# Time-mixing numerator split between the scalar engine and GpSimd, with time-mixing and expert-tile buffers sharing SBUF

A Trainium2 kernel in raw Bass, reviewed for correctness before it was run.

## The reference

~~~python
import numpy as np
import jax
import jax.numpy as jnp
def _softmax(x, axis=-1):
    return jax.nn.softmax(x, axis=axis)
def _gelu(x):
    return jax.nn.gelu(x, approximate=True)
def _silu(x):
    return jax.nn.silu(x)
def _sigmoid(x):
    return jax.nn.sigmoid(x)
def _layernorm(x, axis=-1, eps=1e-05):
    m = jnp.mean(x, axis=axis, keepdims=True)
    v = jnp.var(x, axis=axis, keepdims=True)
    return (x - m) / jnp.sqrt(v + eps)
def _scatter_add(tgt, idx, src, axis=0):
    return tgt.at[idx].add(src)
def _segment_sum(src, seg, n):
    return jax.ops.segment_sum(src, seg, n)
kernel_name = 'mk_perceiver_d1_seqx_r8_d2a0ea'
def setup_inputs(seed: int=0):
    np.random.seed(seed)
    _w = jnp.asarray
    def _rec_inputs():
        import jax
        import jax.numpy as jnp
        _rk = jax.random.key(seed)
        x = -0.0003929 + 0.9999 * jax.random.normal(jax.random.fold_in(_rk, 1), (128, 32, 128), jnp.float32)
        _lenS = 32 - jax.random.randint(jax.random.fold_in(_rk, 7), (128,), 0, max(1, 32 // 4) + 1, jnp.int32)
        _lenS2 = 257 - jax.random.randint(jax.random.fold_in(_rk, 8), (128,), 0, max(1, 257 // 4) + 1, jnp.int32)
        _ctx_768P = jax.random.normal(jax.random.fold_in(_rk, 11), (128, 16, 96), jnp.float32)
        _ctx_768c = jax.random.dirichlet(jax.random.fold_in(_rk, 511), 0.3 * jnp.ones((16,), jnp.float32), (128, 257))
        _ctx_768t = jnp.einsum('bsk,bkd->bsd', _ctx_768c, _ctx_768P)
        _ctx_768t = _ctx_768t * jax.lax.rsqrt(jnp.mean(jnp.square(_ctx_768t)) + 1e-12) * 0.953939
        ctx_768 = -0.00055796 + 0.999787 * (_ctx_768t + 0.3 * jax.random.normal(jax.random.fold_in(_rk, 611), (128, 257, 96), jnp.float32))
        return (x, ctx_768)
    x, ctx_768 = _rec_inputs()
    def _L0_xattn_setup():
        import jax, jax.numpy as jnp
        import numpy as np
        HEADS = 16
        DIM_HEAD = 64
        SCALE = DIM_HEAD ** (-0.5)
        key = jax.random.key(seed)
        ks = jax.random.split(key, 6)
        B, N, C = (4, 512, 128)
        M, Cc = (64, 96)
        inner = HEADS * DIM_HEAD
        s = lambda d: d ** (-0.5)
        return {'x': jax.random.normal(ks[0], (B, N, C), jnp.float32), 'context': jax.random.normal(ks[1], (B, M, Cc), jnp.float32), 'Wq': jax.random.normal(ks[2], (C, inner), jnp.float32) * s(C), 'Wk': jax.random.normal(ks[3], (Cc, inner), jnp.float32) * s(Cc), 'Wv': jax.random.normal(ks[4], (Cc, inner), jnp.float32) * s(Cc), 'Wo': jax.random.normal(ks[5], (inner, C), jnp.float32) * s(inner), 'bo': jnp.zeros((C,), jnp.float32)}
    _L0_xattn_all = _L0_xattn_setup()
    _L0_xattn_in = {k: v for k, v in _L0_xattn_all.items() if k in ('Wq', 'Wk', 'Wv', 'Wo', 'bo')}
    del _L0_xattn_all
    def _L0_attn_setup():
        import jax, jax.numpy as jnp
        import numpy as np
        B, T, C, H = (4, 256, 128, 16)
        D = C // H
        def _wkv_parallel(k, v, exp_w, exp_u):
            Tn = k.shape[1]
            exp_k = jnp.exp(k)
            exp_ek_v = exp_k * v
            t_idx = jnp.arange(Tn, dtype=k.dtype)
            log_alpha = jnp.log(exp_w)
            alpha_pow = jnp.exp(t_idx[None, :, None, None] * log_alpha)
            alpha_next_pow = alpha_pow * exp_w
            f_a = exp_ek_v / alpha_next_pow
            f_b = exp_k.sum(-1, keepdims=True) / alpha_next_pow
            cs_a = jnp.cumsum(f_a, axis=1)
            cs_b = jnp.cumsum(f_b, axis=1)
            zero_a = jnp.zeros_like(cs_a[:, :1])
            zero_b = jnp.zeros_like(cs_b[:, :1])
            excl_a = jnp.concatenate([zero_a, cs_a[:, :-1]], axis=1)
            excl_b = jnp.concatenate([zero_b, cs_b[:, :-1]], axis=1)
            state_a = jnp.nan_to_num(alpha_pow * excl_a, nan=0.0, posinf=0.0)
            state_b = jnp.nan_to_num(alpha_pow * excl_b, nan=0.0, posinf=0.0)
            exp_u_k = exp_u * exp_k
            num = state_a + exp_u_k * v
            den = jnp.maximum(state_b + exp_u_k.sum(-1, keepdims=True), 1e-06)
            return num / den
        key = jax.random.key(seed)
        ks = jax.random.split(key, 10)
        s = 1.0 / np.sqrt(C)
        return {'x': jax.random.normal(ks[0], (B, T, C), jnp.float32), 'mix_k': jax.random.uniform(ks[1], (1, 1, C), jnp.float32), 'mix_v': jax.random.uniform(ks[2], (1, 1, C), jnp.float32), 'mix_r': jax.random.uniform(ks[3], (1, 1, C), jnp.float32), 'W_key': jax.random.normal(ks[4], (C, C), jnp.float32) * s, 'W_value': jax.random.normal(ks[5], (C, C), jnp.float32) * s, 'W_receptance': jax.random.normal(ks[6], (C, C), jnp.float32) * s, 'W_output': jax.random.normal(ks[7], (C, C), jnp.float32) * s, 'time_decay': jax.random.normal(ks[8], (H,), jnp.float32) - 5.0, 'time_first': jax.random.normal(ks[9], (H,), jnp.float32)}
    _L0_attn_all = _L0_attn_setup()
    _L0_attn_in = {k: v for k, v in _L0_attn_all.items() if k in ('mix_k', 'mix_v', 'mix_r', 'W_key', 'W_value', 'W_receptance', 'W_output', 'time_decay', 'time_first')}
    del _L0_attn_all
    def _L0_ffn_setup():
        import jax, jax.numpy as jnp
        import numpy as np
        D_MODEL, D_FF, N_EXP = (128, 512, 8)
        key = jax.random.key(seed)
        ks = jax.random.split(key, 8)
        s = lambda fan_in: 1.0 / np.sqrt(fan_in)
        x = jax.random.normal(ks[0], (4, 256, D_MODEL), dtype=jnp.float32)
        Wr = jax.random.uniform(ks[1], (N_EXP, D_MODEL), jnp.float32, -s(D_MODEL), s(D_MODEL))
        br = jax.random.uniform(ks[2], (N_EXP,), jnp.float32, -s(D_MODEL), s(D_MODEL))
        W1 = jax.random.uniform(ks[3], (N_EXP, D_FF, D_MODEL), jnp.float32, -s(D_MODEL), s(D_MODEL))
        b1 = jax.random.uniform(ks[4], (N_EXP, D_FF), jnp.float32, -s(D_MODEL), s(D_MODEL))
        W2 = jax.random.uniform(ks[5], (N_EXP, D_MODEL, D_FF), jnp.float32, -s(D_FF), s(D_FF))
        b2 = jax.random.uniform(ks[6], (N_EXP, D_MODEL), jnp.float32, -s(D_FF), s(D_FF))
        return {'x': x, 'Wr': Wr, 'br': br, 'W1': W1, 'b1': b1, 'W2': W2, 'b2': b2}
    _L0_ffn_all = _L0_ffn_setup()
    _L0_ffn_in = {k: v for k, v in _L0_ffn_all.items() if k in ('Wr', 'br', 'W1', 'b1', 'W2', 'b2')}
    del _L0_ffn_all
    return {'x': x, 'ctx_768': ctx_768, 'L0_xattn_Wq': _L0_xattn_in['Wq'], 'L0_xattn_Wk': _L0_xattn_in['Wk'], 'L0_xattn_Wv': _L0_xattn_in['Wv'], 'L0_xattn_Wo': _L0_xattn_in['Wo'], 'L0_xattn_bo': _L0_xattn_in['bo'], 'L0_attn_mix_k': _L0_attn_in['mix_k'], 'L0_attn_mix_v': _L0_attn_in['mix_v'], 'L0_attn_mix_r': _L0_attn_in['mix_r'], 'L0_attn_W_key': _L0_attn_in['W_key'], 'L0_attn_W_value': _L0_attn_in['W_value'], 'L0_attn_W_receptance': _L0_attn_in['W_receptance'], 'L0_attn_W_output': _L0_attn_in['W_output'], 'L0_attn_time_decay': _L0_attn_in['time_decay'], 'L0_attn_time_first': _L0_attn_in['time_first'], 'L0_ffn_Wr': _L0_ffn_in['Wr'], 'L0_ffn_br': _L0_ffn_in['br'], 'L0_ffn_W1': _L0_ffn_in['W1'], 'L0_ffn_b1': _L0_ffn_in['b1'], 'L0_ffn_W2': _L0_ffn_in['W2'], 'L0_ffn_b2': _L0_ffn_in['b2']}
def reference(x, ctx_768, L0_xattn_Wq, L0_xattn_Wk, L0_xattn_Wv, L0_xattn_Wo, L0_xattn_bo, L0_attn_mix_k, L0_attn_mix_v, L0_attn_mix_r, L0_attn_W_key, L0_attn_W_value, L0_attn_W_receptance, L0_attn_W_output, L0_attn_time_decay, L0_attn_time_first, L0_ffn_Wr, L0_ffn_br, L0_ffn_W1, L0_ffn_b1, L0_ffn_W2, L0_ffn_b2):
    import jax
    import jax.numpy as jnp
    def _L0_xattn_ref(x, context, Wq, Wk, Wv, Wo, bo):
        import jax, jax.numpy as jnp
        import numpy as np
        HEADS = 16
        DIM_HEAD = 64
        SCALE = DIM_HEAD ** (-0.5)
        B, N, _ = x.shape
        M = context.shape[1]
        q = (x @ Wq).reshape(B, N, HEADS, DIM_HEAD).transpose(0, 2, 1, 3)
        k = (context @ Wk).reshape(B, M, HEADS, DIM_HEAD).transpose(0, 2, 1, 3)
        v = (context @ Wv).reshape(B, M, HEADS, DIM_HEAD).transpose(0, 2, 1, 3)
        dots = jnp.einsum('bhnd,bhmd->bhnm', q, k) * SCALE
        attn = jax.nn.softmax(dots, axis=-1)
        out = jnp.einsum('bhnm,bhmd->bhnd', attn, v)
        out = out.transpose(0, 2, 1, 3).reshape(B, N, HEADS * DIM_HEAD)
        return out @ Wo + bo
    def _L0_attn_ref(x, mix_k, mix_v, mix_r, W_key, W_value, W_receptance, W_output, time_decay, time_first):
        import jax, jax.numpy as jnp
        import numpy as np
        B, T, C, H = (4, 256, 128, 16)
        D = C // H
        def _wkv_parallel(k, v, exp_w, exp_u):
            Tn = k.shape[1]
            exp_k = jnp.exp(k)
            exp_ek_v = exp_k * v
            t_idx = jnp.arange(Tn, dtype=k.dtype)
            log_alpha = jnp.log(exp_w)
            alpha_pow = jnp.exp(t_idx[None, :, None, None] * log_alpha)
            alpha_next_pow = alpha_pow * exp_w
            f_a = exp_ek_v / alpha_next_pow
            f_b = exp_k.sum(-1, keepdims=True) / alpha_next_pow
            cs_a = jnp.cumsum(f_a, axis=1)
            cs_b = jnp.cumsum(f_b, axis=1)
            zero_a = jnp.zeros_like(cs_a[:, :1])
            zero_b = jnp.zeros_like(cs_b[:, :1])
            excl_a = jnp.concatenate([zero_a, cs_a[:, :-1]], axis=1)
            excl_b = jnp.concatenate([zero_b, cs_b[:, :-1]], axis=1)
            state_a = jnp.nan_to_num(alpha_pow * excl_a, nan=0.0, posinf=0.0)
            state_b = jnp.nan_to_num(alpha_pow * excl_b, nan=0.0, posinf=0.0)
            exp_u_k = exp_u * exp_k
            num = state_a + exp_u_k * v
            den = jnp.maximum(state_b + exp_u_k.sum(-1, keepdims=True), 1e-06)
            return num / den
        Bn, Tn, Cn = x.shape
        x_prev = jnp.pad(x, ((0, 0), (1, 0), (0, 0)))[:, :-1]
        k = (x * mix_k + x_prev * (1.0 - mix_k)) @ W_key.T
        v = (x * mix_v + x_prev * (1.0 - mix_v)) @ W_value.T
        r = jax.nn.sigmoid((x * mix_r + x_prev * (1.0 - mix_r)) @ W_receptance.T)
        k4 = k.reshape(Bn, Tn, H, D)
        v4 = v.reshape(Bn, Tn, H, D)
        exp_w = jnp.exp(-jnp.exp(time_decay)).reshape(1, 1, H, 1)
        exp_u = jnp.exp(time_first).reshape(1, 1, H, 1)
        wkv = _wkv_parallel(k4, v4, exp_w, exp_u).reshape(Bn, Tn, Cn)
        return r * wkv @ W_output.T
    def _L0_ffn_ref(x, Wr, br, W1, b1, W2, b2):
        import jax, jax.numpy as jnp
        import numpy as np
        D_MODEL, D_FF, N_EXP = (128, 512, 8)
        B, S, D = x.shape
        xf = x.reshape(-1, D)
        logits = xf @ Wr.T + br
        expert_idx = jnp.argmax(logits, axis=-1)
        h = jax.nn.relu(jnp.einsum('td,efd->etf', xf, W1) + b1[:, None, :])
        y = jnp.einsum('etf,edf->etd', h, W2) + b2[:, None, :]
        out = y[expert_idx, jnp.arange(xf.shape[0])]
        return out.reshape(B, S, D)
    x = x + _L0_xattn_ref(_layernorm(x, axis=-1), ctx_768, L0_xattn_Wq, L0_xattn_Wk, L0_xattn_Wv, L0_xattn_Wo, L0_xattn_bo)
    x = x + _L0_attn_ref(_layernorm(x, axis=-1), L0_attn_mix_k, L0_attn_mix_v, L0_attn_mix_r, L0_attn_W_key, L0_attn_W_value, L0_attn_W_receptance, L0_attn_W_output, L0_attn_time_decay, L0_attn_time_first)
    x = x + _L0_ffn_ref(_layernorm(x, axis=-1), L0_ffn_Wr, L0_ffn_br, L0_ffn_W1, L0_ffn_b1, L0_ffn_W2, L0_ffn_b2)
    return x
_drawn_inputs = setup_inputs
def setup_inputs(seed=0):
    import zlib
    import numpy as np
    out = dict(_drawn_inputs(seed))
    spreads = {'L0_xattn_bo': (0.0, 0.1)}
    factors = {'L0_attn_mix_k': 3.364,
     'L0_attn_mix_v': 2.957,
     'L0_attn_mix_r': 3.138,
     'L0_attn_time_decay': 7.86,
     'L0_attn_time_first': 2.749,
     'L0_ffn_b1': 3.193}
    for name, (base, spread) in spreads.items():
        noise = np.random.default_rng([zlib.crc32(name.encode()), seed]).standard_normal(out[name].shape)
        drawn = base * np.exp(spread * noise) if base else spread * noise
        out[name] = jnp.asarray(drawn.astype(out[name].dtype))
    for name, factor in factors.items():
        out[name] = (out[name] * factor).astype(out[name].dtype)
    return out
~~~

## The kernel before

This version passed the check below.

Parts that the change does not touch are left out, as marked.

~~~python
from contextlib import ExitStack
import concourse.bass as bass
from concourse import mybir
ALU = mybir.AluOpType
ACT = mybir.ActivationFunctionType
AX = mybir.AxisListType
F32 = mybir.dt.float32
F16 = mybir.dt.float16
I32 = mybir.dt.int32
U32 = mybir.dt.uint32
P = 128
EPS = 1e-5
FMAX = 3.4028234663852886e38
def wait(eng, sem, value):
    if isinstance(value, int) and value <= 0:
        return
    eng.wait_ge(sem, value)
class Chain:
    def __init__(self, eng, sem):
        self.eng, self.sem, self.base, self.count = eng, sem, 0, 0
    def at(self, base):
        self.base, self.count = base, 0
# ... lines 23 to 29 left out
def perceiver_layer_kernel(nc, x, ctx, Wq, Wk, Wv, Wo, bo, mix_k, mix_v, mix_r, W_key, W_value,
                           W_rec, W_out, decay, first, Wr, br, W1, b1, W2, b2, out):
    B, N, C = x.shape
    _, M, CC = ctx.shape
    HD = Wq.shape[1]
    H = 16
    D = HD // H
    SCALE = float(D) ** -0.5
    TOK = B * N
    G = TOK // P
    GB = P // N
    QT = H * N // P
    Q = H * N
    MC = M // P
    LAST = M - 1
    assert M == MC * P + 1 and Q == 512
    NP2 = 2
    CH = 8
    CT = G // CH
    SEQ = CT * GB
    T = CT * P
    E = Wr.shape[0]
    FF = W1.shape[1]
    FC = FF // P
    HS = C // H
    R3 = 3
    LR = R3 * QT
    RW = C + 3
    NT = G + E
    UN = 4
    NV = UN + 3
    NK = NT // UN + 2
    FAR = 1 << 20
    top = ExitStack()
    def sb(name, shape, dt=F32):
        return top.enter_context(nc.sbuf_tensor(name, shape, dt))
    def sem(name):
        return top.enter_context(nc.semaphore(name))
    with top:
        bank = [top.enter_context(nc.psum_tensor(f"bank{i}", [P, 512], F32)) for i in range(8)]
        R = sb("R", [P, G, RW])
        X = R[:, :, 0:C]
# ... lines 72 to 131 left out
        s_elo = sem("s_elo")
        s_left = sem("s_left")
        s_L12 = sem("s_L12")
        s_T = sem("s_T")
        s_Th = sem("s_Th")
        s_Tl = sem("s_Tl")
        s_PV = sem("s_PV")
        s_Oh = sem("s_Oh")
        s_Ol = sem("s_Ol")
        s_y = sem("s_y")
        s_res = sem("s_res")
        s_w2 = sem("s_w2")
        s_w2T = sem("s_w2T")
        s_w2Tc = sem("s_w2Tc")
        s_tab = sem("s_tab")
        s_texp = sem("s_texp")
        s_tdve = sem("s_tdve")
        s_m = {n: sem("m_" + n) for n in ("w", "zero", "xn", "xT", "xc", "k", "v", "r", "ek", "er", "er1", "sum", "esum", "dx", "mdx", "xm",
                                          "ekv", "fab", "cs", "st", "rec", "o", "y", "res", "ch")}
        s_w3 = sem("s_w3")
        s_w3r = sem("s_w3r")
        s_w3T = sem("s_w3T")
        s_w3h = sem("s_w3h")
        s_w3l = sem("s_w3l")
        s_small = sem("s_small")
        s_smallT = sem("s_smallT")
        s_ftab = sem("s_ftab")
        s_fill = sem("s_fill")
        s_row = sem("s_row")
        s_hot = sem("s_hot")
        s_cnt = sem("s_cnt")
        s_pos = sem("s_pos")
        s_te = sem("s_te")
        s_sorted = sem("s_sorted")
        s_route = sem("s_route")
        s_f = {n: sem("f_" + n) for n in ("xn", "xT", "xc", "lg", "rt")}
        s_xs = [sem(f"s_xs{u}") for u in range(4)]
        s_store = [sem(f"s_store{u}") for u in range(4)]
        s_t = {n: sem("t_" + n) for n in ("xn", "xT", "xh", "xl", "h", "hr", "hh", "hl", "y", "yb", "out")}
        block = top.enter_context(nc.Block())
        arena = ExitStack()
        def asb(name, shape, dt=F32):
            return arena.enter_context(nc.sbuf_tensor(name, shape, dt))
# ... lines 175 to 188 left out
        Z = asb("Z", [LR, NP2, GB, QT, CC], F16)
        MP = M + 1
# ... lines 191 to 199 left out
        Th = asb("Th", [P, NP2, MC, Q], F16)
        Tl = asb("Tl", [P, NP2, MC, Q], F16)
        L12 = asb("L12", [LR, NP2, P], F16)
        Oh = asb("Oh", [CC, NP2, H, P], F16)
        Ol = asb("Ol", [CC, NP2, H, P], F16)
        warena = ExitStack()
        wq_r = warena.enter_context(nc.sbuf_tensor("wq_r", [P, HD], F32))
        wk_r = warena.enter_context(nc.sbuf_tensor("wk_r", [CC, HD], F32))
        wv_r = warena.enter_context(nc.sbuf_tensor("wv_r", [CC, HD], F32))
        wo_r = warena.enter_context(nc.sbuf_tensor("wo_r", [P, H // 2, C], F32))
        wqT = warena.enter_context(nc.sbuf_tensor("wqT", [P, H // 2, P], F32))
        wkT = warena.enter_context(nc.sbuf_tensor("wkT", [P, H // 2, CC], F32))
        wvT = warena.enter_context(nc.sbuf_tensor("wvT", [P, H // 2, CC], F32))
        warena.close()
        arena.close()
        late = ExitStack()
        def lsb(name, shape, dt=F32):
            return late.enter_context(nc.sbuf_tensor(name, shape, dt))
        xT33 = lsb("xT33", [P, 2, SEQ, N + 1])
        dx = lsb("dx", [P, T])
        mdx = lsb("mdx", [P, 2, T])
        xm = lsb("xm", [P, 2, 2, T])
        ek = lsb("ek", [P, 2, T])
        er = lsb("er", [P, 2, T])
        er1 = lsb("er1", [P, 2, T])
        esum = lsb("esum", [P, 2, T])
        ekv = lsb("ekv", [P, 2, T])
        fab = lsb("fab", [P, 2, T])
        cs = lsb("cs", [P, 2, SEQ, N + 1])
        sraw = lsb("sraw", [P, 2, T])
        scl = lsb("scl", [P, 2, T])
        sst = lsb("sst", [P, 2, T])
        num = lsb("num", [P, 2, T])
        den = lsb("den", [P, T])
        rec = lsb("rec", [P, 2, T])
        oT = lsb("oT", [P, T])
        w1r = lsb("w1r", [P, E, FC, C])
        w2fr = lsb("w2fr", [P, E, FF])
        W1h = lsb("W1h", [P, E, FF], F16)
        W1l = lsb("W1l", [P, E, FF], F16)
        W2h = lsb("W2h", [P, E, FF], F16)
        W2l = lsb("W2l", [P, E, FF], F16)
        wrr = lsb("wrr", [E, C])
        wrT = lsb("wrT", [P, E])
        brb = lsb("brb", [P, E])
        b1r = lsb("b1r", [E * FC, P])
        b1T = lsb("b1T", [P, E * FC])
        b2b = lsb("b2b", [P, E, C + 1])
        desc = lsb("desc", [P, E])
        tri = lsb("tri", [P, P], F16)
        onesh = lsb("onesh", [P, P], F16)
        onesr = lsb("onesr", [P, G])
        kk = lsb("kk", [P, E, G])
        ti = lsb("ti", [P, NT, E])
        fill = lsb("fill", [P, RW])
        x3T = lsb("x3T", [P, 2, T])
        lg = lsb("lg", [P, G, E])
        eq = lsb("eq", [P, G, E])
        wt = lsb("wt", [P, G, E])
        hot = lsb("hot", [P, G, E], F16)
        mx = lsb("mx", [P, G])
        cnt = lsb("cnt", [P, G, E])
        run = lsb("run", [P, G, E])
        before = lsb("before", [P, G, E])
        slot = lsb("slot", [P, G, E])
        gt = lsb("gt", [P, E, G])
        tiles = lsb("tiles", [P, E])
        ends = lsb("ends", [P, E])
        offs = lsb("offs", [P, E])
        ge = lsb("ge", [P, NT, E])
        te = lsb("te", [P, NT])
        tep = lsb("tep", [P, UN * NK + NV])
        pkf = lsb("pkf", [P, NK])
        pk = lsb("pk", [P, NK], I32)
        posf = lsb("posf", [P, G])
        pos = lsb("pos", [P, G], U32)
        xs = lsb("xs", [P, UN, RW])
        xsn = lsb("xsn", [P, 2, C])
        xsh = lsb("xsh", [P, 2, P], F16)
        xsl = lsb("xsl", [P, 2, P], F16)
        hr = lsb("hr", [P, 2, FC, P])
        hh = lsb("hh", [P, UN, FC, P], F16)
        hl = lsb("hl", [P, UN, FC, P], F16)
        yb = lsb("yb", [P, UN, C + 1])
        yout = lsb("yout", [P, UN, C])
        idx = lsb("idx", [P, UN], U32)
        late.close()
        bankh = [b[:, :].bitcast(F16) for b in bank]
        zdram = nc.dram_tensor("last_rows", [R3, B, CC], F16, kind="Internal").ap()
        SB = (0, 1, 2, 0)
        xt_dram = x.rearrange("(g b) n c -> (b n) g c", b=GB)
        out_rows = out.rearrange("b n c -> (b n) c")
        sorted_rows = nc.dram_tensor("sorted_rows", [NT * P, RW], F32, kind="Internal").ap()
        ctx_main = ctx[:, 0:MC * P, :].rearrange("b (p s) c -> p b s c", s=MC)
        col = lambda a: a.rearrange("a b c -> c (a b)")
        def heads(buf, k):
            return buf[:, :, :].rearrange("p (q two) c -> p two q c", two=2)[:, k % 2, 4 * (k // 2):4 * (k // 2) + 4, :]
        def where(it, j):
            return 8 * it + j, 2 * it + j // GB, j % GB, (j // GB) % NP2
        def pe_ctxT(n, s8, s4):
            wait(nc.tensor, s_clo, n + 1)
            wait(nc.tensor, s_cT, n)
            wait(nc.tensor, s_L12, n - 2)
            for half, src in enumerate((chi, clo)):
# ... lines 304 to 317 left out
        QB = (0, 1, 6, 0)
        def pe_q(k, c, tok, b=3, free=None):
            wait(nc.tensor, s_ql, k if free is None else free)
            for hh in range(QT):
                h = QT * c + hh
                for k, (w, a) in enumerate(((Ahi, x1h), (Ahi, x1l), (Alo, x1h))):
                    last = nc.tensor.matmul(bank[b][0:CC, hh * P:(hh + 1) * P], w[:, h, :], a[:, tok],
                                            start=(k == 0), stop=(k == 2))
            last.then_inc(s_q, 1)
# ... lines 327 to 389 left out
        def act_step(it, j):
            n, g, jj, gp = where(it, j)
            if exists(n - 1):
                wait(nc.scalar, s_PV, n - 2)
                for c in range(MC):
                    wait(nc.scalar, s_T, MC * (n - 1) + c + 1)
                    nc.scalar.activation(Th[:, n_par(j - 1), c, :], bank[4 + c][:, :], ACT.Copy).then_inc(s_Th, 1)
            for t in range(QT):
                if exists(n + 1):
# ... lines 399 to 406 left out
            if exists(n - 1):
# ... lines 408 to 410 left out
                nc.scalar.activation(Oh[:, ((j - 1) // GB) % NP2, :, ((j - 1) % GB) * N:((j - 1) % GB + 1) * N],
                                     bank[6][0:CC, :].rearrange("p (h t) -> p h t", h=H), ACT.Copy).then_inc(s_Oh, 1)
        def q_view(buf, par, c):
            return buf[:, par, :, c * P:(c + 1) * P].rearrange("p b (h t) -> p h b t", h=QT)
        def act_q(k, par, c, b=3):
            wait(nc.scalar, s_q, k + 1)
            wait(nc.scalar, s_S, QT * (k - c) - QT * GB)
            nc.scalar.activation(q_view(qh, par, c), bank[b][0:CC, :].rearrange("p (h b t) -> p h b t", h=QT, b=GB),
                                 ACT.Copy).then_inc(s_qh, 1)
        def dve_q(k, par, c, b=3):
            wait(nc.vector, s_qh, k + 1)
            nc.vector.tensor_tensor(q_view(ql, par, c), bank[b][0:CC, :].rearrange("p (h b t) -> p h b t", h=QT, b=GB),
                                    q_view(qh, par, c), ALU.subtract).then_inc(s_ql, 1)
        def dve_step(it, j):
# ... lines 425 to 451 left out
            if jj == 1 and exists(g - 1, G):
                wait(nc.vector, s_y, g)
                tile = X[:, bass.ds(g - 1, 1), :].rearrange("p o c -> p (o c)")
                nc.vector.tensor_tensor(tile, tile, bank[7][:, 512 - C:512], ALU.add).then_inc(s_res, 1)
            if exists(n - 1):
                wait(nc.vector, s_Oh, n)
# ... lines 458 to 525 left out
        LS = G + 6 + 5
# ... lines 527 to 538 left out
        def dve_rstd(chain, phase):
            nc.vector.tensor_tensor(varp[:, :], varp[:, :], tmpv[:, :], ALU.add).then_inc(s_var, 1)
            nc.vector.wait_ge(s_var, phase)
            nc.vector.wait_ge(s_std, phase)
# ... lines 543 to 562 left out
        def _(sp):
            GX = G // 4
# ... lines 565 to 608 left out
            sp.dma_start(sorted_rows.rearrange("(t p) c -> p t c", p=P),
                         fill[:, :].unsqueeze(1).broadcast_to([P, NT, RW])).then_inc(s_fill, 16)
            for e in range(E):
                sp.dma_start(w1r[:, e, :, :], W1[e].rearrange("(f p) d -> p f d", p=P)).then_inc(s_w3r, 16)
                sp.dma_start(w2fr[:, e, :], W2[e]).then_inc(s_w3r, 16)
            sp.wait_ge(s_sorted, 16 * G)
            def load_tile(s, u):
                wait(sp, s_t["xn"], s - UN + 1)
                wait(sp, s_t["yb"], s - UN + 1)
                sp.dma_start(xs[:, u, :], sorted_rows[bass.ds(P * s, P), :]).then_inc(s_xs[u], 16)
            for u in range(UN):
                load_tile(u, u)
# ... lines 621 to 626 left out
        def _(pool):
# ... lines 628 to 645 left out
            for i in range(CH):
                pool.wait_ge(s_xn1, i + 1)
                xc = X[:, CT * i:CT * (i + 1), :]
                nc.gpsimd.tensor_tensor(xc, xc, bob[:, :].unsqueeze(1).broadcast_to([P, CT, C]), ALU.add)\
                    .then_inc(s_bo, 1)
            nc.gpsimd.iota(tt[:, :], pattern=[[1, N + 1]], base=0, channel_multiplier=0,
# ... lines 652 to 662 left out
            pool.wait_ge(s_res, G)
            nc.gpsimd.memset(xT33[:, :, :, 0:1], 0.0).then_inc(s_m["zero"], 1)
            nc.gpsimd.memset(cs[:, :, :, 0:1], 0.0).then_inc(s_m["zero"], 1)
            nc.gpsimd.iota(desc[:, :], pattern=[[-1, E]], base=E, channel_multiplier=0,
                           allow_small_or_imprecise_dtypes=True).then_inc(s_m["zero"], 1)
# ... lines 668 to 670 left out
            nc.gpsimd.memset(b2b[:, :, C:C + 1], 0.0).then_inc(s_ftab, 1)
            nc.gpsimd.memset(fill[:, :], 0.0).then_inc(s_ftab, 1)
            nc.gpsimd.iota(kk[:, :, :], pattern=[[0, E], [P, G]], base=0, channel_multiplier=0,
                           allow_small_or_imprecise_dtypes=True).then_inc(s_ftab, 1)
            nc.gpsimd.iota(ti[:, :, :], pattern=[[1, NT], [0, E]], base=0, channel_multiplier=0,
                           allow_small_or_imprecise_dtypes=True).then_inc(s_ftab, 1)
            pool.wait_ge(s_ftab, 7)
            nc.gpsimd.iota(fill[:, C:C + 1], pattern=[[1, 1]], base=FAR, channel_multiplier=1,
                           allow_small_or_imprecise_dtypes=True).then_inc(s_ftab, 1)
            nc.gpsimd.iota(R[:, :, C], pattern=[[P, G]], base=0, channel_multiplier=1,
                           allow_small_or_imprecise_dtypes=True).then_inc(s_ftab, 1)
            pool.wait_ge(s_ftab, 9)
            nc.gpsimd.affine_select(out=tri[:, :], in_=tri[:, :], compare_op=ALU.is_gt, fill=0.0, base=0,
                                    pattern=[[1, P]], channel_multiplier=-1).then_inc(s_ftab, 1)
            def pool_mix(it, u):
                s, p = 2 * it + u, u % 2
                if exists(s, CH):
                    for k in range(2):
                        wait(pool, s_m["ch"], 7 * (s - 1) + k + 3)
                        wait(pool, s_m["cs"], 2 * s + k + 1)
                        nc.gpsimd.tensor_tensor(time(sraw[:, k, :]), cs[:, k, :, 0:N], over_seqs(apw[:, 0:N]), ALU.mult)\
                            .then_inc(s_m["st"], 1)
                if exists(s + 2, CH):
                    wait(pool, s_m["mdx"], s + 2)
                    wait(pool, s_m["xc"], s + 3)
                    nc.gpsimd.tensor_tensor(time(dx[:, :]), xT33[:, p, :, 1:N + 1], xT33[:, p, :, 0:N], ALU.subtract)\
                        .then_inc(s_m["dx"], 1)
                if exists(s + 1, CH):
                    q = 1 - p
                    wait(pool, s_m["cs"], 2 * s + 2)
                    wait(pool, s_m["ekv"], s + 2)
                    nc.gpsimd.tensor_tensor(time(fab[:, 0, :]), time(ekv[:, q, :]), over_seqs(iap[:, 1:N + 1]), ALU.mult)\
                        .then_inc(s_m["fab"], 1)
                    wait(pool, s_m["esum"], s + 2)
                    nc.gpsimd.tensor_tensor(time(fab[:, 1, :]), time(esum[:, q, :]), over_seqs(iap[:, 1:N + 1]), ALU.mult)\
                        .then_inc(s_m["fab"], 1)
                if exists(s + 2, CH):
                    wait(pool, s_m["v"], s + 1)
                    wait(pool, s_m["r"], s + 1)
                    wait(pool, s_m["mdx"], s + 3)
                    for k in range(2):
                        nc.gpsimd.tensor_tensor(time(xm[:, p, k, :]), time(mdx[:, k, :]), xT33[:, p, :, 0:N], ALU.add)\
                            .then_inc(s_m["xm"], 1)
                if exists(s, CH):
                    wait(pool, s_m["y"], s)
                    wait(pool, s_m["rec"], s + 1)
                    nc.gpsimd.tensor_tensor(oT[:, :], num[:, p, :], rec[:, p, :], ALU.mult).then_inc(s_m["o"], 1)
            over_pairs(pool_mix)(pool)
            pool.wait_ge(s_fill, 16)
            pool.wait_ge(s_row, 2)
            pool.wait_ge(s_pos, 1)
            pool.wait_ge(s_te, 1)
            for g in range(G):
                nc.gpsimd.indirect_dma_start(sorted_rows, bass.IndirectOffsetOnAxis(ap=pos[:, g:g + 1], axis=0),
                                             R[:, g, :], None, bounds_check=NT * P - 1).then_inc(s_sorted, 16)
            def pool_tile(it, u, expert):
                s = UN * it + u
                if exists(s - 3, NT):
                    wait(pool, s_t["out"], s - 2)
                if exists(s + 1, NT):
                    w = (u + 1) % UN
                    e = expert(u + 1)
                    wait(pool, s_xs[w], 16 * (it + 1 + (u + 1) // UN))
                    pool.wait_ge(s_w3, 32)
                    nc.gpsimd.tensor_tensor(yb[:, w, :], xs[:, w, 0:C + 1],
                                            b2b[:, bass.ds(e, 1), :].rearrange("p o c -> p (o c)"), ALU.add)\
                        .then_inc(s_t["yb"], 1)
                if exists(s - 3, NT):
                    v = (u - 3) % UN
                    nc.gpsimd.indirect_dma_start(out_rows, bass.IndirectOffsetOnAxis(ap=idx[:, v:v + 1], axis=0),
                                                 yout[:, v, :], None, bounds_check=TOK - 1, oob_is_err=False)\
                        .then_inc(s_store[v], 16)
            over_tiles(pool, pool_tile)
        @block.scalar
        def _(act):
            act_std(1)
            for k in range(6):
                act.wait_ge(s_wT, k + 1)
                dst, w = ((wqT, P), (wkT, CC), (wvT, CC))[k // 2]
                nc.scalar.activation(dst[:, 4 * (k % 2):4 * (k % 2) + 4, :],
                                     bank[k % 2][:, 0:4 * w].rearrange("p (a c) -> p a c", a=4), ACT.Copy)\
                    .then_inc(s_wTc, 1)
            for k in range(CH):
                act.wait_ge(s_ab, k + 1)
                if k < 4:
                    nc.scalar.activation(heads(Ahi, k),
                                         bank[2 + k % 2][:, 0:4 * CC].rearrange("p (a c) -> p a c", a=4), ACT.Copy,
                                         scale=SCALE).then_inc(s_abh, 1)
                else:
                    nc.scalar.activation(heads(Bhi, k - 4),
                                         bank[2 + k % 2][0:CC, :].rearrange("p (a c) -> p a c", a=4), ACT.Copy)\
                        .then_inc(s_abh, 1)
                act.wait_ge(s_x1T, k + 1)
                nc.scalar.activation(x1h[:, T * k:T * (k + 1)], bank[4 + k % 2][:, :], ACT.Copy).then_inc(s_x1h, 1)
                if k >= CH - QT:
                    c = k - (CH - QT)
# ... lines 767 to 769 left out
            act.wait_ge(s_smallT, 1)
            nc.scalar.activation(wrT[:, :], bank[0][:, 0:E], ACT.Copy).then_inc(s_smallT, 1)
            nc.scalar.activation(b1T[:, :], bank[0][:, E:E + E * FC], ACT.Copy).then_inc(s_smallT, 1)
            act.wait_ge(s_w2T, 1)
            nc.scalar.activation(w2T[:, :, :].rearrange("p a c -> p (a c)"), bank[1][:, :], ACT.Copy).then_inc(s_w2Tc, 1)
            act.wait_ge(s_w2, 16 * (7 + 2 * HS))
            nc.scalar.activation(nlw[:, :], dcy[:, :], ACT.Exp).then_inc(s_texp, 1)
            act.wait_ge(s_tdve, 1)
            act.wait_ge(s_tab, 1)
            nc.scalar.activation(apw[:, :], tt[:, :], ACT.Exp, scale=nlw2[:, 0:1])\
                .then_inc(s_texp, 1)
            act.wait_ge(s_m["zero"], 1)
            def act_mix(it, u):
                s, p = 2 * it + u, u % 2
                if exists(s + 1, CH):
                    q = 1 - p
                    wait(act, s_m["fab"], 2 * s)
                    wait(act, s_m["rec"], s)
                    wait(act, s_m["sum"], s + 2)
                    nc.scalar.activation(esum[:, q, :], bank[4][:, :], ACT.Copy).then_inc(s_m["esum"], 1)
                if exists(s + 2, CH):
                    wait(act, s_m["k"], s + 1)
                    wait(act, s_m["xm"], 2 * s + 2)
                    wait(act, s_m["xT"], s + 3)
                    nc.scalar.activation(xT33[:, p, :, 1:N + 1], time(bank[0][:, :]), ACT.Copy).then_inc(s_m["xc"], 1)
                if exists(s + 1, CH):
                    wait(act, s_m["er1"], s)
                    wait(act, s_m["r"], s + 2)
                    nc.scalar.activation(er[:, q, :], bank[3][:, :], ACT.Exp, scale=-1.0).then_inc(s_m["er"], 1)
                if exists(s + 2, CH):
                    wait(act, s_m["xm"], 2 * s + 4)
                    wait(act, s_m["dx"], s + 3)
                    for k in range(2):
                        last = nc.scalar.activation(mdx[:, k, :], dx[:, :], ACT.Copy, scale=mix[:, 1 + k:2 + k])
                    last.then_inc(s_m["mdx"], 1)
                if exists(s + 1, CH):
                    wait(act, s_m["er"], s + 2)
                    nc.scalar.activation(er1[:, q, :], er[:, q, :], ACT.Copy, bias=1.0).then_inc(s_m["er1"], 1)
                if exists(s + 2, CH):
                    wait(act, s_m["ekv"], s + 1)
                    wait(act, s_m["k"], s + 3)
                    nc.scalar.activation(ek[:, p, :], bank[1][:, :], ACT.Exp).then_inc(s_m["ek"], 1)
            over_pairs(act_mix)(act)
            act_std(3)
            for i in range(CH):
                act.wait_ge(s_f["xT"], i + 1)
                wait(act, s_f["rt"], i - 1)
                nc.scalar.activation(x3T[:, i % 2, :], bank[4 * (i % 2)][:, :], ACT.Copy).then_inc(s_f["xc"], 1)
            for k in range(2 * E):
                dst = (W1h, W2h)[k % 2]
                act.wait_ge(s_w3T, k + 1)
                nc.scalar.activation(dst[:, k // 2, :], bank[4 + k % 4][:, :], ACT.Copy).then_inc(s_w3h, 1)
            act.wait_ge(s_te, 1)
            act.wait_ge(s_f["lg"], CH)
            def act_tile(it, u, expert):
                s = UN * it + u
                if exists(s, NT):
                    v = u % 2
                    e = expert(u)
                    wait(act, s_t["hl"], s - 1)
                    wait(act, s_t["h"], s + 1)
                    act.wait_ge(s_smallT, 3)
                    for f in range(FC):
                        last = nc.scalar.activation(hr[:, v, f, :], bank[2 + v][:, f * P:(f + 1) * P], ACT.Relu,
                                                    bias=b1T[:, bass.ds(FC * e + f, 1)])
                    last.then_inc(s_t["hr"], 1)
                if exists(s + 2, NT):
                    wait(act, s_t["h"], s + 1)
                    wait(act, s_t["xT"], s + 3)
                    nc.scalar.activation(xsh[:, u % 2, :], bank[u % 2][:, 0:P], ACT.Copy).then_inc(s_t["xh"], 1)
                if exists(s, NT):
                    wait(act, s_t["y"], s - 3)
                    wait(act, s_t["hr"], s + 1)
                    nc.scalar.activation(hh[:, u % UN, :, :], hr[:, u % 2, :, :], ACT.Copy).then_inc(s_t["hh"], 1)
            over_tiles(act, act_tile)
        @block.tensor
        def _(pe):
# ... lines 847 to 886 left out
            nc.tensor.transpose(bank[0][:, 0:E], wrr[:, :], identf[0:E, 0:E])
            nc.tensor.transpose(bank[0][:, E:E + E * FC], b1r[:, :], identf[0:E * FC, 0:E * FC]).then_inc(s_smallT, 1)
            pe.wait_ge(s_w2Tc, 1)
            pe.wait_ge(s_smallT, 3)
            pe.wait_ge(s_tab, 5)
            pe.wait_ge(s_m["w"], 2)
            def pe_mix(it, u):
# ... lines 894 to 898 left out
                if exists(s + 1, CH):
                    for k, (b, done, free) in enumerate(((2, "v", "ekv"), (3, "r", "er"))):
                        wait(pe, s_m[free], s + 1)
                        wait(pe, s_m["xm"], 2 * s + k + 3)
                        nc.tensor.matmul(bank[b][:, :], w2T[:, 1 + k, :], xm[:, 1 - p, k, :], start=True, stop=True)\
                            .then_inc(s_m[done], 1)
                if exists(s + 2, CH):
                    wait(pe, s_m["ek"], s + 2)
                    wait(pe, s_m["xc"], s + 3)
                    nc.tensor.matmul(bank[1][:, :], wka[:, :], xT33[:, p, :, 1:N + 1], start=True, stop=False)
                    nc.tensor.matmul(bank[1][:, :], wkb[:, :], xT33[:, p, :, 0:N], start=False, stop=True)\
                        .then_inc(s_m["k"], 1)
                    wait(pe, s_m["esum"], s + 2)
                    wait(pe, s_m["ek"], s + 3)
                    nc.tensor.matmul(bank[4][:, :], blk[:, :], ek[:, p, :], start=True, stop=True).then_inc(s_m["sum"], 1)
                if exists(s, CH):
                    wait(pe, s_m["res"], s)
                    wait(pe, s_m["o"], s + 1)
                    for t in range(CT):
# ... lines 918 to 947 left out
            def pe_tile(it, u, expert):
                s = UN * it + u
                v = u % 2
                if exists(s, NT):
                    e = expert(u)
                    wait(pe, s_t["xl"], s + 1)
                    wait(pe, s_t["hr"], s - 1)
                    pe.wait_ge(s_w3l, 2 * E)
                    for f in range(FC):
# ... lines 957 to 961 left out
                if exists(s + 2, NT):
                    wait(pe, s_t["xn"], s + 3)
                    wait(pe, s_t["xl"], s + 1)
                    nc.tensor.transpose(bank[v][:, 0:P], xsn[:, v, :], identf[:, :]).then_inc(s_t["xT"], 1)
                if exists(s - 2, NT):
                    e = expert(u - 2)
                    wait(pe, s_t["hl"], s - 1)
                    wait(pe, s_t["out"], s - 3)
                    pe.wait_ge(s_w3l, 2 * E)
# ... lines 971 to 978 left out
        def _(dve):
# ... lines 980 to 1011 left out
            dve.wait_ge(s_w2, 16 * (7 + 2 * HS))
            chain.link(nc.vector.tensor_scalar(omm[:, :], mix[:, 0:1], -1.0, 1.0, ALU.mult, ALU.add))
            dve.wait_ge(s_texp, 1)
            nc.vector.tensor_scalar(nlw2[:, :], nlw[:, :], -1.0, None, ALU.mult).then_inc(s_tdve, 1)
            dve.wait_ge(s_texp, 2)
            chain.link(nc.vector.reciprocal(iap[:, :], apw[:, :]))
            dve.wait_ge(s_w2Tc, 1)
            nc.vector.tensor_scalar(wka[:, :], w2T[:, 0, :], mix[:, 0:1], None, ALU.mult).then_inc(s_m["w"], 1)
            nc.vector.tensor_scalar(wkb[:, :], w2T[:, 0, :], omm[:, :], None, ALU.mult).then_inc(s_m["w"], 1)
            dve.wait_ge(s_m["zero"], 3)
            def dve_mix(it, u):
                s, p = 2 * it + u, u % 2
                if exists(s - 2, CH):
                    wait(dve, s_m["res"], s - 1)
                if exists(s + 2, CH):
                    wait(dve, s_m["xT"], s + 1)
                    dve_norm(s + 2, p, s_m["xn"])
                if exists(s - 2, CH):
                    for t in range(CT):
                        dve_stats(CT * (s - 2) + t)
                if exists(s - 1, CH):
                    wait(dve, s_m["y"], s)
                    xc = X[:, bass.ds(CT * (s - 1), CT), :]
                    nc.vector.tensor_tensor(xc, xc, bank[5][:, :].rearrange("p (t c) -> p t c", t=CT), ALU.add)\
                        .then_inc(s_m["res"], 1)
                if exists(s, CH):
                    ch = lambda n: wait(dve, s_m["ch"], 7 * s + n)
                    for k in range(2):
                        wait(dve, s_m["st"], 2 * s + k + 1)
                        nc.vector.tensor_scalar(scl[:, k, :], sraw[:, k, :], -FMAX, FMAX, ALU.max, ALU.min)\
                            .then_inc(s_m["ch"], 1)
                    for k in range(2):
                        ch(1 + k)
                        nc.vector.scalar_tensor_tensor(sst[:, k, :], sraw[:, k, :], FMAX, scl[:, k, :],
                                                       ALU.is_le, ALU.mult).then_inc(s_m["ch"], 1)
                if exists(s + 1, CH):
                    q = 1 - p
                    wait(dve, s_m["o"], s)
                    wait(dve, s_m["ek"], s + 2)
                    wait(dve, s_m["v"], s + 2)
                    nc.vector.tensor_tensor(ekv[:, q, :], ek[:, q, :], bank[2][:, :], ALU.mult).then_inc(s_m["ekv"], 1)
                if exists(s, CH):
                    ch(4)
                    nc.vector.scalar_tensor_tensor(den[:, :], esum[:, p, :], nlw[:, 1:2], sst[:, 1, :], ALU.mult, ALU.add)\
                        .then_inc(s_m["ch"], 1)
                    nc.vector.scalar_tensor_tensor(num[:, p, :], ekv[:, p, :], nlw[:, 1:2], sst[:, 0, :], ALU.mult, ALU.add)\
                        .then_inc(s_m["ch"], 1)
                    wait(dve, s_m["er1"], s + 1)
                    ch(5)
                    nc.vector.scalar_tensor_tensor(den[:, :], den[:, :], 1e-6, er1[:, p, :], ALU.max, ALU.mult)\
                        .then_inc(s_m["ch"], 1)
                    ch(7)
                    nc.vector.reciprocal(rec[:, p, :], den[:, :]).then_inc(s_m["rec"], 1)
                if exists(s + 1, CH):
                    for k in range(2):
                        wait(dve, s_m["st"], 2 * s + k + 1)
                        wait(dve, s_m["fab"], 2 * s + k + 3)
                        for b in range(SEQ):
                            last = nc.vector.tensor_tensor_scan(cs[:, k, b, 1:N + 1], onesn[:, :],
                                                                fab[:, k, b * N:(b + 1) * N], 0.0, ALU.mult, ALU.add)
                        last.then_inc(s_m["cs"], 1)
            over_pairs(dve_mix)(dve)
            dve.wait_ge(s_m["res"], CH)
            dve_var(chain, 2 * LS + 2)
            dve_rstd(chain, 3)
            nc.vector.tensor_copy(R[:, :, C + 1], mean[:, :]).then_inc(s_row, 1)
            nc.vector.tensor_copy(R[:, :, C + 2], rst[:, :]).then_inc(s_row, 1)
            dve.wait_ge(s_w3, 32)
            for i in range(-2, CH):
                if i + 2 < CH:
# ... lines 1082 to 1086 left out
                nc.vector.tensor_tensor(lg[:, CT * i:CT * (i + 1), :],
                                        bank[1 + 4 * (i % 2)][:, 0:CT * E].rearrange("p (t e) -> p t e", e=E),
                                        brb[:, :].unsqueeze(1).broadcast_to([P, CT, E]), ALU.add)\
                    .then_inc(s_f["lg"], 1)
            dve.wait_ge(s_f["lg"], CH)
# ... lines 1092 to 1102 left out
            for e in range(E):
                r.mark(nc.vector.tensor_tensor_scan(run[:, :, e], onesr[:, :], cnt[:, :, e], 0.0, ALU.mult, ALU.add))
            dve.wait_ge(s_route, r.count)
            r.mark(nc.vector.tensor_tensor(before[:, :, :], run[:, :, :], cnt[:, :, :], ALU.subtract))
            r.link(nc.vector.tensor_tensor(gt[:, :, :], run[:, G - 1, :].unsqueeze(2).broadcast_to([P, E, G]), kk[:, :, :],
                                           ALU.is_gt))
            r.link(nc.vector.tensor_reduce(tiles[:, :], gt[:, :, :], AX.X, ALU.add))
            r.link(nc.vector.tensor_tensor_scan(ends[:, :], onesr[:, 0:E], tiles[:, :], 0.0, ALU.mult, ALU.add))
            r.mark(nc.vector.tensor_tensor(ge[:, :, :], ti[:, :, :], ends[:, :].unsqueeze(1).broadcast_to([P, NT, E]),
# ... lines 1112 to 1134 left out
            def dve_tile(it, u, expert):
# ... lines 1136 to 1148 left out
                if exists(s, NT):
                    wait(dve, s_t["y"], s - 3)
                    wait(dve, s_t["hh"], s + 1)
                    nc.vector.tensor_tensor(hl[:, u % UN, :, :], hr[:, u % 2, :, :], hh[:, u % UN, :, :], ALU.subtract)\
                        .then_inc(s_t["hl"], 1)
                if exists(s - 2, NT):
                    v, w = u % 2, (u - 2) % UN
                    wait(dve, s_t["yb"], s - 1)
                    wait(dve, s_store[w], 16 * (it + (u - 2) // UN))
                    nc.vector.tensor_copy(idx[:, w:w + 1], yb[:, w, C:C + 1])
# ... lines 1159 to 1162 left out
_INS = ['x', 'ctx_768', 'L0_xattn_Wq', 'L0_xattn_Wk', 'L0_xattn_Wv', 'L0_xattn_Wo', 'L0_xattn_bo',
# ... lines 1164 to 1166 left out
_OUTS = [((128, 32, 128), 'float32')]
def kernel(**inputs):
# ... lines 1169 to 1174 left out
    for name in _INS:
        a = _np.ascontiguousarray(inputs[name])
        arrays[f"in_{name}_dram"] = a
        args.append(nc.dram_tensor(f"in_{name}_dram", a.shape, _mybir.dt.from_np(a.dtype), kind="ExternalInput").ap())
    for i, (shape, dtype) in enumerate(_OUTS):
        dt = _mybir.dt.from_np(_np.dtype(dtype))
        args.append(nc.dram_tensor(f"out_{i}_dram", shape, dt, kind="ExternalOutput").ap())
# ... lines 1182 to 1185 left out
~~~

## The change

The change takes the numerator of the WKV quotient off the vector engine. The scalar engine scales `ekv` by exp(time_first) into a new double buffer `ekw`, and GpSimd adds the clipped state and then multiplies by the reciprocal. Two semaphores, `ekw` and `num`, carry the new hand-offs, and the vector chain shrinks from seven counted steps to six. To make room, the mixing buffers move to the end of the late region, where the expert-tile buffers later reuse the same bytes.

~~~diff
--- before.py
+++ after.py
@@ -146,9 +146,9 @@
         s_tab = sem("s_tab")
         s_texp = sem("s_texp")
         s_tdve = sem("s_tdve")
         s_m = {n: sem("m_" + n) for n in ("w", "zero", "xn", "xT", "xc", "k", "v", "r", "ek", "er", "er1", "sum", "esum", "dx", "mdx", "xm",
-                                          "ekv", "fab", "cs", "st", "rec", "o", "y", "res", "ch")}
+                                          "ekv", "ekw", "num", "fab", "cs", "st", "rec", "o", "y", "res", "ch")}
         s_w3 = sem("s_w3")
         s_w3r = sem("s_w3r")
         s_w3T = sem("s_w3T")
         s_w3h = sem("s_w3h")
@@ -214,26 +214,8 @@
         arena.close()
         late = ExitStack()
         def lsb(name, shape, dt=F32):
             return late.enter_context(nc.sbuf_tensor(name, shape, dt))
-        xT33 = lsb("xT33", [P, 2, SEQ, N + 1])
-        dx = lsb("dx", [P, T])
-        mdx = lsb("mdx", [P, 2, T])
-        xm = lsb("xm", [P, 2, 2, T])
-        ek = lsb("ek", [P, 2, T])
-        er = lsb("er", [P, 2, T])
-        er1 = lsb("er1", [P, 2, T])
-        esum = lsb("esum", [P, 2, T])
-        ekv = lsb("ekv", [P, 2, T])
-        fab = lsb("fab", [P, 2, T])
-        cs = lsb("cs", [P, 2, SEQ, N + 1])
-        sraw = lsb("sraw", [P, 2, T])
-        scl = lsb("scl", [P, 2, T])
-        sst = lsb("sst", [P, 2, T])
-        num = lsb("num", [P, 2, T])
-        den = lsb("den", [P, T])
-        rec = lsb("rec", [P, 2, T])
-        oT = lsb("oT", [P, T])
         w1r = lsb("w1r", [P, E, FC, C])
         w2fr = lsb("w2fr", [P, E, FF])
         W1h = lsb("W1h", [P, E, FF], F16)
         W1l = lsb("W1l", [P, E, FF], F16)
@@ -272,18 +254,45 @@
         pkf = lsb("pkf", [P, NK])
         pk = lsb("pk", [P, NK], I32)
         posf = lsb("posf", [P, G])
         pos = lsb("pos", [P, G], U32)
-        xs = lsb("xs", [P, UN, RW])
-        xsn = lsb("xsn", [P, 2, C])
-        xsh = lsb("xsh", [P, 2, P], F16)
-        xsl = lsb("xsl", [P, 2, P], F16)
-        hr = lsb("hr", [P, 2, FC, P])
-        hh = lsb("hh", [P, UN, FC, P], F16)
-        hl = lsb("hl", [P, UN, FC, P], F16)
-        yb = lsb("yb", [P, UN, C + 1])
-        yout = lsb("yout", [P, UN, C])
-        idx = lsb("idx", [P, UN], U32)
+        mixing = ExitStack()
+        def msb(name, shape, dt=F32):
+            return mixing.enter_context(nc.sbuf_tensor(name, shape, dt))
+        xT33 = msb("xT33", [P, 2, SEQ, N + 1])
+        dx = msb("dx", [P, T])
+        mdx = msb("mdx", [P, 2, T])
+        xm = msb("xm", [P, 2, 2, T])
+        ek = msb("ek", [P, 2, T])
+        er = msb("er", [P, 2, T])
+        er1 = msb("er1", [P, 2, T])
+        esum = msb("esum", [P, 2, T])
+        ekv = msb("ekv", [P, 2, T])
+        fab = msb("fab", [P, 2, T])
+        cs = msb("cs", [P, 2, SEQ, N + 1])
+        sraw = msb("sraw", [P, 2, T])
+        scl = msb("scl", [P, 2, T])
+        sst = msb("sst", [P, 2, T])
+        ekw = msb("ekw", [P, 2, T])
+        num = msb("num", [P, T])
+        den = msb("den", [P, T])
+        rec = msb("rec", [P, 2, T])
+        oT = msb("oT", [P, T])
+        mixing.close()
+        tiled = ExitStack()
+        def fsb(name, shape, dt=F32):
+            return tiled.enter_context(nc.sbuf_tensor(name, shape, dt))
+        xs = fsb("xs", [P, UN, RW])
+        xsn = fsb("xsn", [P, 2, C])
+        xsh = fsb("xsh", [P, 2, P], F16)
+        xsl = fsb("xsl", [P, 2, P], F16)
+        hr = fsb("hr", [P, 2, FC, P])
+        hh = fsb("hh", [P, UN, FC, P], F16)
+        hl = fsb("hl", [P, UN, FC, P], F16)
+        yb = fsb("yb", [P, UN, C + 1])
+        yout = fsb("yout", [P, UN, C])
+        idx = fsb("idx", [P, UN], U32)
+        tiled.close()
         late.close()
         bankh = [b[:, :].bitcast(F16) for b in bank]
         zdram = nc.dram_tensor("last_rows", [R3, B, CC], F16, kind="Internal").ap()
         SB = (0, 1, 2, 0)
@@ -685,9 +694,9 @@
             def pool_mix(it, u):
                 s, p = 2 * it + u, u % 2
                 if exists(s, CH):
                     for k in range(2):
-                        wait(pool, s_m["ch"], 7 * (s - 1) + k + 3)
+                        wait(pool, s_m["ch"], 6 * (s - 1) + k + 3)
                         wait(pool, s_m["cs"], 2 * s + k + 1)
                         nc.gpsimd.tensor_tensor(time(sraw[:, k, :]), cs[:, k, :, 0:N], over_seqs(apw[:, 0:N]), ALU.mult)\
                             .then_inc(s_m["st"], 1)
                 if exists(s + 2, CH):
@@ -711,11 +720,16 @@
                     for k in range(2):
                         nc.gpsimd.tensor_tensor(time(xm[:, p, k, :]), time(mdx[:, k, :]), xT33[:, p, :, 0:N], ALU.add)\
                             .then_inc(s_m["xm"], 1)
                 if exists(s, CH):
+                    wait(pool, s_m["o"], s)
+                    wait(pool, s_m["ekw"], s + 1)
+                    wait(pool, s_m["ch"], 6 * s + 3)
+                    nc.gpsimd.tensor_tensor(num[:, :], ekw[:, p, :], sst[:, 0, :], ALU.add).then_inc(s_m["num"], 1)
                     wait(pool, s_m["y"], s)
+                    wait(pool, s_m["num"], s + 1)
                     wait(pool, s_m["rec"], s + 1)
-                    nc.gpsimd.tensor_tensor(oT[:, :], num[:, p, :], rec[:, p, :], ALU.mult).then_inc(s_m["o"], 1)
+                    nc.gpsimd.tensor_tensor(oT[:, :], num[:, :], rec[:, p, :], ALU.mult).then_inc(s_m["o"], 1)
             over_pairs(pool_mix)(pool)
             pool.wait_ge(s_fill, 16)
             pool.wait_ge(s_row, 2)
             pool.wait_ge(s_pos, 1)
@@ -808,8 +822,12 @@
                 if exists(s + 2, CH):
                     wait(act, s_m["ekv"], s + 1)
                     wait(act, s_m["k"], s + 3)
                     nc.scalar.activation(ek[:, p, :], bank[1][:, :], ACT.Exp).then_inc(s_m["ek"], 1)
+                if exists(s + 1, CH):
+                    wait(act, s_m["num"], s)
+                    wait(act, s_m["ekv"], s + 2)
+                    nc.scalar.activation(ekw[:, q, :], ekv[:, q, :], ACT.Copy, scale=nlw[:, 1:2]).then_inc(s_m["ekw"], 1)
             over_pairs(act_mix)(act)
             act_std(3)
             for i in range(CH):
                 act.wait_ge(s_f["xT"], i + 1)
@@ -1034,34 +1052,34 @@
                     xc = X[:, bass.ds(CT * (s - 1), CT), :]
                     nc.vector.tensor_tensor(xc, xc, bank[5][:, :].rearrange("p (t c) -> p t c", t=CT), ALU.add)\
                         .then_inc(s_m["res"], 1)
                 if exists(s, CH):
-                    ch = lambda n: wait(dve, s_m["ch"], 7 * s + n)
+                    ch = lambda n: wait(dve, s_m["ch"], 6 * s + n)
                     for k in range(2):
                         wait(dve, s_m["st"], 2 * s + k + 1)
                         nc.vector.tensor_scalar(scl[:, k, :], sraw[:, k, :], -FMAX, FMAX, ALU.max, ALU.min)\
                             .then_inc(s_m["ch"], 1)
+                    wait(dve, s_m["num"], s)
                     for k in range(2):
                         ch(1 + k)
                         nc.vector.scalar_tensor_tensor(sst[:, k, :], sraw[:, k, :], FMAX, scl[:, k, :],
                                                        ALU.is_le, ALU.mult).then_inc(s_m["ch"], 1)
                 if exists(s + 1, CH):
                     q = 1 - p
-                    wait(dve, s_m["o"], s)
+                    wait(dve, s_m["ekw"], s)
+                    wait(dve, s_m["fab"], 2 * s + 1)
                     wait(dve, s_m["ek"], s + 2)
                     wait(dve, s_m["v"], s + 2)
                     nc.vector.tensor_tensor(ekv[:, q, :], ek[:, q, :], bank[2][:, :], ALU.mult).then_inc(s_m["ekv"], 1)
                 if exists(s, CH):
                     ch(4)
                     nc.vector.scalar_tensor_tensor(den[:, :], esum[:, p, :], nlw[:, 1:2], sst[:, 1, :], ALU.mult, ALU.add)\
                         .then_inc(s_m["ch"], 1)
-                    nc.vector.scalar_tensor_tensor(num[:, p, :], ekv[:, p, :], nlw[:, 1:2], sst[:, 0, :], ALU.mult, ALU.add)\
-                        .then_inc(s_m["ch"], 1)
                     wait(dve, s_m["er1"], s + 1)
                     ch(5)
                     nc.vector.scalar_tensor_tensor(den[:, :], den[:, :], 1e-6, er1[:, p, :], ALU.max, ALU.mult)\
                         .then_inc(s_m["ch"], 1)
-                    ch(7)
+                    ch(6)
                     nc.vector.reciprocal(rec[:, p, :], den[:, :]).then_inc(s_m["rec"], 1)
                 if exists(s + 1, CH):
                     for k in range(2):
                         wait(dve, s_m["st"], 2 * s + k + 1)
~~~

## The check

The check is the build for the chip, then a run in the instruction-level simulator with its race detector on. The run must end, and the outputs must be finite and agree with the reference within bounds. The ways it can end:

A. it passes
B. a data race: two accesses to the same memory (SBUF, PSUM or DRAM) that nothing orders, a PSUM bank conflict among them
C. a semaphore race: a wait that different increments can meet, or an increment or clear that is not ordered with a wait and can change what the wait sees
D. deadlock or hang: instructions wait on each other for ever, whether the build finds the cycle, the simulator stops, or the run times out
E. NaN or inf turns up in an output or on the way
F. wrong values: finite, but they differ from the reference by more than the check allows
G. a read of memory that was never written or still holds another tile's data, or an access out of bounds
H. the build refuses the kernel: no space, an operand or instruction that the hardware rules do not allow, or a check of the builder such as low-precision accumulation
I. the chip stops the program with an error

## The review, before the run

**`ch` recount.** Per index the vector engine now increments twice for `scl` (1, 2), twice for `sst` (3, 4), once for `den` (5) and once for the max/mult (6). The inner waits `ch(1 + k)`, `ch(4)`, `ch(5)`, `ch(6)` fit. GpSimd rewrites `sraw[k]` after `6 * (s - 1) + k + 3`, which is `sst[k]` of the previous index. It reads `sst[:, 0, :]` after `6 * s + 3`, which is `sst[0]` of this index. No 7 remains in the shown code.

**`ekw`.** ACT writes index s+1 in half q after `ekv` reaches s+2, so its input is finished. It waits for `num` at s, so GpSimd has read index s-1 from that half. GpSimd waits for `ekw` at s+1 and reads half p = s%2. Parity agrees, and `q` is bound under the same `exists(s + 1, CH)`.

**`ekv`.** Half q last held index s-1. Its readers are now `fab[0]` (count 2s-1) and `ekw` (count s). The vector engine waits for `fab` at 2s+1 and `ekw` at s. The `fab` threshold is stricter than needed. It still cannot block, because the previous trip's scan already waited for that count.

**`num`, now single.** GpSimd waits for `o` at s before the overwrite and for `num` at s+1 before its own read. The Trainium skill's page "GPSIMD Engine Reference" says consecutive Pool instructions are no barrier between cores where a different core wrote the data. The explicit wait closes this in any case.

**What the removed `wait(dve, s_m["o"], s)` protected.**
- `rec[p]` needs `o` at s-1. The new `wait(dve, s_m["num"], s)` implies it, since that `num` was issued after GpSimd waited for `o` at s-1.
- `den` needs the previous reciprocal finished, and `sst[1]` the previous `den` step. GpSimd passed `rec` at s before issuing `sraw` for s, and the vector engine waits on `st` from that `sraw`.
- `sst[0]` is read by GpSimd, and `num` at s covers it.

**Deadlock.** ACT's last step in trip s needs `ekv` s+2. That needs `v` s+2 (PE, same trip, from the previous trip's `xm`), `ek` s+2 and `ekw` s, both from earlier ACT trips. GpSimd's `num` of s needs `ekw` from ACT trip s-1 and `sst[0]` of the same trip, whose only new wait is for `num` s-1. No cycle appears. At s = -1 and 0 the nonpositive waits vanish, and `fab` 1 at s = 0 comes from GpSimd trip -1.

**`nlw` read by ACT.** ACT wrote it, the vector engine waited for `s_texp` 1, and ACT waited for `s_tdve` 1. A Copy with a per-partition scale already serves `mdx`.

**Tile buffers over mixing buffers.** Mixing needs about 74 KB per partition and the tile set about 20 KB. `xs` and `xsn` fall on `xT33`, `hr` on `xT33`, `dx` and `mdx`, `hh`, `hl` and `yb` on `mdx` and `xm`, and `yout` and `idx` on or near `ek`. The first write is `load_tile`, after `sp.wait_ge(s_sorted, 16 * G)`. Those scatters follow the whole mixing loop on GpSimd and `s_pos`, which follows all residuals and the router. The other tile buffers are downstream of `s_xs`. No early initialisation of a tile buffer is shown.

**Late buffers moved by about 72 KB.** This deserves the least trust. `w1r` through `pos` now start at the arena base, over attention buffers they may not have covered before. GpSimd writes follow `pool.wait_ge(s_res, G)`. The expert weight loads follow the `fill` store on the same queue, and `fill` is made after that wait. The loads of `wrr`, `b1r`, `brb` and `b2b` lie in omitted lines. If they ran without a wait for the end of attention, the old offset could have hidden it.

**Space and numerics.** The late region shrinks by roughly 18 KB, and only two semaphores are added. The arithmetic is the same fp32 product and sum.

A 86%, B 7%, C 1%, D 2%, E 0.5%, F 1%, G 1%, H 1%, I 0.5%.

Forecast: A.

## The result

The version passed the check.

## Which parts matter

Each of these was run through the same check:

- the change without its part at lines 689 to 717 (from `wait(pool, s_m["ch"], 7 * (s - 1) + k + 3)`) of the kernel before: was refused by the build ("IndexError: too many indices for AP: access pattern is 2-dimensional, but 3 were indexed /   line 635, in perceiver_layer_kernel: @block.gpsimd /   line 727, in _: over_pairs(pool_mix)(pool)")
- the change without its part at lines 812 to 1038 (from `over_pairs(act_mix)(act)`) of the kernel before: deadlocked ("DeadlockException: Deadlock detected! / simulate(): machine quiescent with 25 timeline(s) still parked — deadlock: /   core 0 I-186: parked on SemWait { wait: SyncWait { sync_type: semaphore, id: 199, ant_name: Some("s_sorted"), wait_mode: sem_ge_imm, wait_value: Some(512), wait_reg: None }, receive_overhead_ns: 0 }")
- the change without its part at lines 1043 to 1049 (from `for k in range(2):`) of the kernel before: passed the check

## Why

**Hand-offs from ACT to GpSimd.** ACT writes `ekw` for index s+1 after `wait(act, s_m["ekv"], s + 2)`, and GpSimd reads index s after `wait(pool, s_m["ekw"], s + 1)`. The half is reused only after `wait(act, s_m["num"], s)`. The part at lines 812 to 1038 holds this ACT step and the `6 * s + n` lambda, and without it the program deadlocked.

In code order, the printed waiter is `sp.wait_ge(s_sorted, 16 * G)` in the sync stream. With G = 32 that is the 512 in the message. The scatters that raise `s_sorted` come later in the listing, in the GpSimd stream, after `over_pairs(pool_mix)(pool)`. GpSimd's wait for `ekw` at 1, at s = 0, sits inside that loop and has nothing left to raise it. By this reading the sync engine waits for GpSimd, and GpSimd waits for a removed instruction. The message prints one of 25 parked timelines, so the middle of the chain comes from the code.

**The counter `ch`.** Six increments per index now match the factor 6 in both engines. The same run also restored `7 * s + n`. At s = 1 that makes `ch(4)` wait for 11 when only 6 + 4 = 10 increments precede it in the vector engine's own stream, which would stop that engine alone. The missing `ekw` stops GpSimd earlier, so that run does not test the stale factor. The stale factor by itself was not run.

**`num` as a single 2-D buffer.** GpSimd overwrites it after `wait(pool, s_m["o"], s)` and reads it after `wait(pool, s_m["num"], s + 1)`. Leaving the GpSimd part out kept the index `num[:, p, :]`, and the build refused it with "access pattern is 2-dimensional, but 3 were indexed". This shows that shape and use must change together. Removing only one of the two GpSimd waits was not run.

**The vector waits.** The part at lines 1043 to 1049 adds `wait(dve, s_m["num"], s)` and replaces the `o` wait with the `ekw` and `fab` waits. Without it the check still passed, and the code shows why.
- `st` for index s comes from a GpSimd instruction issued after trip s-1 passed its waits for `num` at s and `ekw` at s. The vector engine's `wait(dve, s_m["st"], 2 * s + k + 1)` therefore already orders the reuse of `sst[0]` and of that half of `ekv` after its `ekw` reader.
- `num` at s was issued after GpSimd waited for `o` at s-1, so the half of `rec` is free too.
- The `fab` reader of that half of `ekv` was waited for two trips earlier, before the scan.

The restored `o` wait also implies the `ekw` order. Removing all three new waits with no `o` wait in their place was not run.

**Shared SBUF.** The mixing set (about 74 KB per partition) and the tile set (about 20 KB) start at the same address. The first tile write shown is `load_tile`, after all 32 scatters. Those follow the GpSimd mixing loop and `pool.wait_ge(s_row, 2)`, and the vector engine raises `s_row` after `dve.wait_ge(s_m["res"], CH)`. A write into `xs` during the mixing loop could have hit live data in `xT33`.

**Not settled.** No run isolates the new layout. The remaining late buffers moved down by about 72 KB, and some of their loads lie in omitted lines. For the omitted loads the evidence is two passes with this layout and the race detector on: the whole version and the run without the vector waits.

## On a chip

The pass gives no timing, and the Trainium skill's page "GPSIMD Engine Reference" puts a two-input elementwise op there at about half the vector engine's speed, so a gain from moving the numerator is open. The page "VectorE: DVE Perf Modes" also names a trn2 bug in which high-rate semaphore increments from one engine can deadlock another, and it advises spacing dense completion increments from several engines. This change adds two increments per index, on ACT and GpSimd, and removes one on the vector engine; nothing shown tells whether the rate matters here.

## The review in hindsight

The forecast was right. The deciding steps were the recount of `ch` to six and the pairing of `ekw` and `num` across ACT and GpSimd, with a trip-by-trip deadlock argument that included the nonpositive waits at the start.

One argument was correct but incomplete. The review wrote "`sst[0]` is read by GpSimd, and `num` at s covers it", and it rested the safety of `rec[p]` on the same new wait. The run without that part passed. The wait on `st` just above already carries both orders, because GpSimd waits for `num` at s in trip s-1 before it issues the next `sraw`. The review used a chain of this kind, through `rec` and `st`, for `den` and `sst[1]`, and it saw that the `fab` threshold was stricter than needed. It did not carry the argument over to `num` and `ekw`.

The place it trusted least, the moved late buffers, did not fail in the whole version. No run tests it alone.

## What to carry to other kernels

When a step moves to another engine, check that the new producer's increment exists for every wait on it, and recount every shared counter whose increments per trip changed. The run without the ACT producer and with the old factor deadlocked, and the one parked wait printed was far downstream in the sync engine. When a buffer loses its double-buffer axis, every index into it must change with it. A wait that looks protective may be implied by an earlier one through a third engine, so trace that chain before calling the wait necessary.
